# A change to a kernel

A Trainium2 kernel in Tile. Each change is traced through the code before it is run; then its result is given, and at the end why.

## The inputs

From the reference program:

~~~python
kernel_name = 'mk_flamingo_gated_d2_seqx_r4_36c070'
~~~

The reference program's inputs, by name, type and shape:

~~~text
x: float32 [8, 256, 512]
ctx_2048: float32 [8, 256, 512]
g_xattn: float32 [2]
g_ffn: float32 [2]
L0_ffn_w_gate_up: float32 [4096, 512]
L0_ffn_w_proj: float32 [512, 2048]
L1_xattn_q_w: float32 [512, 512]
L1_xattn_q_b: float32 [512]
L1_xattn_k_w: float32 [512, 512]
L1_xattn_k_b: float32 [512]
L1_xattn_v_w: float32 [512, 512]
L1_xattn_v_b: float32 [512]
L1_xattn_k_img_w: float32 [512, 512]
L1_xattn_k_img_b: float32 [512]
L1_xattn_v_img_w: float32 [512, 512]
L1_xattn_v_img_b: float32 [512]
L1_xattn_o_w: float32 [512, 512]
L1_xattn_o_b: float32 [512]
L1_xattn_norm_q_w: float32 [512]
L1_xattn_norm_k_w: float32 [512]
L1_xattn_norm_k_img_w: float32 [512]
L1_ffn_w_norm: float32 [512]
L1_ffn_w_gv: float32 [4096, 512]
L1_ffn_w_out: float32 [512, 2048]
~~~

## The kernel

This version passes the check below. Parts that the changes do not touch are left out, as marked.

~~~python
import math
from contextlib import ExitStack
import concourse.bass as bass
import concourse.tile as tile
from concourse import mybir
from concourse.masks import make_identity
from concourse._compat import with_exitstack
F32 = mybir.dt.float32
F16 = mybir.dt.float16
BF = mybir.dt.bfloat16
F8 = mybir.dt.float8e4
U8 = mybir.dt.uint8
AF = mybir.ActivationFunctionType
ALU = mybir.AluOpType
AX = mybir.AxisListType
PSUM = bass.MemoryType.PSUM
DRAM = bass.MemoryType.DRAM
P = 128
B, S, D = 8, 256, 512
NT = B * S // P
NH, HD = 16, 32
DC = D // P
HID = 4 * D
HC = HID // P
GROUP = 64
LN_EPS = 1e-5
MAGIC = 12582912.0
MIN_SCALE = 172 * 2.0**-34
QW = 1024
UP0 = 2.0**10
H0 = 2.0**-21
GATE0 = UP0 * D * 129 / 128
TOP = 60000.0
NEVER = -1e30
MP = 3
LAG = 3
AHEAD0 = 1
YB = 4
SR = 8
@with_exitstack
def flamingo_kernel(
    ctx: ExitStack,
    tc: tile.TileContext,
    x: bass.AP,
    cx: bass.AP,
    cxT: bass.AP,
    g_xattn: bass.AP,
    g_ffn: bass.AP,
    guT: bass.AP,
    projT: bass.AP,
    q_wT: bass.AP,
    k_wT: bass.AP,
    v_wT: bass.AP,
    o_wT: bass.AP,
    q_b: bass.AP,
    k_b: bass.AP,
    v_b: bass.AP,
    o_b: bass.AP,
    nq_w: bass.AP,
    nk_w: bass.AP,
    n_w: bass.AP,
# ... lines 62 to 64 left out
):
    nc = tc.nc
    xf = x.rearrange("b s d -> (b s) d")
    of = out.rearrange("b s d -> (b s) d")
    const = ctx.enter_context(tc.tile_pool(name="const", bufs=1))
    small = ctx.enter_context(tc.tile_pool(name="small", bufs=4))
    att = ctx.enter_context(tc.tile_pool(name="att", bufs=2))
    dram = ctx.enter_context(tc.tile_pool(name="dram", bufs=1, space=DRAM))
    ps = ctx.enter_context(tc.tile_pool(name="ps", bufs=1, space=PSUM))
    part_ps = {}
    def bank(tag, shape=(P, 512), dtype=F32, name=None):
        pool, n = part_ps[tag]
        return pool.tile(list(shape), dtype, tag=tag, name=name or tag, bufs=n)
    def banks(stack, name, **tags):
        pool = stack.enter_context(
            tc.tile_pool(name=name, bufs=1, space=PSUM, reuse_waits="tile")
        )
        part_ps.clear()
        part_ps.update({tag: (pool, n) for tag, n in tags.items()})
    def pair(shape, dtype=F32, name="s"):
        return ps.tile(list(shape), dtype, tag="s", name=name, bufs=2)
    xs = {}
    stage = {}
    def reach(i, n):
        assert stage.get(i, 0) == n - 1, (i, n)
        stage[i] = n
    def want(i, n):
        assert stage.get(i, 0) == n, (i, n)
    def load_x(i, pool):
        xs[i] = pool.tile([P, D], F32, tag=f"x{i}", name=f"x{i}", bufs=1)
        nc.sync.dma_start(out=xs[i], in_=xf[i * P : (i + 1) * P, :])
    gates = const.tile([P, 4], F32, name="gates")
    nc.scalar.dma_start(out=gates[:, 0:2], in_=g_xattn.partition_broadcast(P))
    nc.scalar.dma_start(out=gates[:, 2:4], in_=g_ffn.partition_broadcast(P))
    tg = const.tile([P, 4], F32, name="tg")
    nc.scalar.activation(tg, gates, AF.Tanh)
    hid = const.tile([P, 3], F32, name="hid")
    ident = const.tile([P, P], F32, name="ident")
    make_identity(nc, ident)
    ident_b = const.tile([P, P], BF, name="ident_b")
    make_identity(nc, ident_b)
    ones = const.tile([P, HD], F32, name="ones")
    nc.gpsimd.memset(ones, 1.0)
    row1 = const.tile([1, P], F32, name="row1")
    nc.gpsimd.memset(row1, 1.0)
    junk = const.tile([P, D], BF, name="junk")
    mhalf = const.tile([P, 4], F32, name="mhalf")
    nc.gpsimd.memset(mhalf, -0.5)
    blk = const.tile([P, P], BF, name="blk")
# ... lines 114 to 116 left out
    chosen = const.tile([P, DC], F32, name="chosen")
    nc.vector.tensor_reduce(
        chosen,
        ident.rearrange("p (r k g) -> p g r k", r=4, g=DC)[:, :, :, 0:MP],
        AX.XY,
        ALU.add,
    )
    sel = const.tile([P, DC, P], BF, name="sel")
    for g in range(DC):
        nc.vector.tensor_copy(sel[:, g, :], chosen[:, g : g + 1].broadcast_to([P, P]))
    pick = const.tile([P, DC, HD], F32, name="pick")
    nc.gpsimd.memset(pick, 0.0)
    for g in range(DC):
        nc.gpsimd.memset(pick[:, g, SR * g : SR * (g + 1)], 1.0)
    own = const.tile([P, HD], F32, name="own")
    nc.vector.tensor_reduce(own, ident.rearrange("p (r c) -> p c r", r=4), AX.X, ALU.add)
    def masks(name, sign, free):
        t = const.tile([P, 4, HD], F32, tag="mask_t", name="mask_t")
        nc.gpsimd.memset(t, NEVER)
        for base, step, mult in ((0, -HD, 1), (HD - 1, HD, -1)):
            nc.gpsimd.affine_select(
                out=t, in_=t, compare_op=ALU.is_ge, fill=0.0, base=base,
                pattern=[[step, 4], [0, HD]], channel_multiplier=mult,
            )
        nc.gpsimd.affine_select(
            out=t, in_=t, compare_op=ALU.is_ge, fill=0.0, base=-1,
            pattern=[[sign * HD, 4], [sign, HD]], channel_multiplier=-sign,
        )
        moving = const.tile([P, HD], F32, tag="mask_m", name="mask_m")
        nc.vector.tensor_reduce(moving, t.rearrange("p r c -> p c r"), AX.X, ALU.add)
        rest = const.tile([P, 1], F32, tag="mask_r", name="mask_r")
        nc.vector.tensor_scalar_mul(rest, own[:, free : free + 1], NEVER)
        out = const.tile([P, HD], BF, name=f"{name}_m")
        nc.vector.tensor_scalar_add(out, moving, rest)
        fixed = const.tile([P, 4, P], BF, name=f"{name}_f")
        nc.gpsimd.memset(fixed, 0.0)
        kept = slice(0, free) if free else slice(1, HD)
        for i in range(4):
            nc.vector.tensor_copy(fixed[:, i, HD * i + kept.start : HD * i + kept.stop], own[:, kept])
            far = slice(0, HD * i) if free else slice(HD * (i + 1), P)
            n = far.stop - far.start
            if n:
                nc.vector.tensor_copy(fixed[:, i, far], own[:, free : free + 1].broadcast_to([P, n]))
        return fixed, out
    mask_q = masks("mask_q", 1, HD - 1)
    mask_k = masks("mask_k", -1, 0)
    mz = []
    for k in range(2):
        mz.append(const.tile([P, 2, P], BF, name=f"mz{k}"))
        nc.gpsimd.memset(mz[k], 0.0)
    class Tensor:
        held = False
        last = None
        def kept(self, ins):
            if self.held:
                self.last = behind(ins, self.last)
            return ins
        def matmul(self, *args, **kwargs):
            return self.kept(nc.tensor.matmul(*args, **kwargs))
        def transpose(self, *args, **kwargs):
            return self.kept(nc.tensor.transpose(*args, **kwargs))
    pe = Tensor()
    exp = [None]
    def rsqrt(src, n, mult, add):
        t = small.tile([P, 4], F32, tag="rs_t", name="rs_t")
        nc.vector.tensor_scalar(t[:, :n], src, mult, add, ALU.mult, ALU.add)
        r = small.tile([P, 4], F32, tag="rs_r", name="rs_r")
        nc.gpsimd.tensor_tensor(r[:, :n], t[:, :n], mhalf[:, :n], ALU.pow)
        return r
    def moments(tiles):
        mv = small.tile([P, 2, 2], F32, tag="ln_mv", name="ln_mv")
        for i, t in enumerate(tiles):
            st = small.tile([P, 6], F32, tag="ln_st", name="ln_st")
            nc.vector.bn_stats(st, t)
            nc.vector.bn_aggr(mv[:, i, :], st)
        return mv
    def layernorm(tiles, pool, tag, square=1.0):
        n = len(tiles)
        mv = moments(tiles)
        nc.vector.tensor_scalar_mul(mv[:, :n, 0], mv[:, :n, 0], -1.0)
        r = rsqrt(mv[:, :n, 1], n, square, square * LN_EPS)
        ys = []
        for i, t in enumerate(tiles):
            y = pool.tile([P, D], F32, tag=tag, name=tag, bufs=YB)
            nc.gpsimd.tensor_scalar(y, t, mv[:, i, 0:1], r[:, i : i + 1], ALU.add, ALU.mult)
            ys.append(y)
        return ys
    def elementwise(engine, dst, a, b, op):
        (nc.vector if engine == "V" else nc.gpsimd).tensor_tensor(dst, a, b, op)
    def behind(ins, last):
        if last is not None:
            tc.add_manual_dep(
                ins.ins,
                last.ins.name,
                mybir.DependencyInfo(mybir.DependencyClass.NoSync, mybir.DependencyReason.DATA),
                reason="behind",
            )
        return ins
    class Row:
        last = None
        def matmul(self, *args, **kwargs):
            self.last = behind(pe.matmul(*args, **kwargs), self.last)
    def diagonal(s):
        return s.rearrange("p (b k) -> p b k", b=2)[:, :, 0:P]
    def masked(row, s, fixed, moving):
        for i in range(4):
            for r in HEADS:
                rows = slice(HD * r, HD * (r + 1))
                row.matmul(
                    diagonal(s[r // 2][:, r % 2, :])[:, :, HD * i : HD * (i + 1)],
                    lhsT=fixed[rows, i, :],
                    rhs=moving[rows].unsqueeze(1).broadcast_to([HD, 2, HD]),
                    start=(i == 0),
                    stop=False,
                    skip_group_check=True,
                )
    HEADS = (2, 3, 0, 1)
    def turned(srcs, dst):
        t = pair((P, 2, DC, P), name="turned")
        for i, src in enumerate(srcs):
            for c in range(DC):
                pe.transpose(t[:, i, c, :], src[:, c * P : (c + 1) * P], ident)
        nc.scalar.copy(dst.rearrange("p c (i t) -> p i c t", i=2), t)
    def linear(dst, srcT, i, w):
        for c in range(DC):
            pe.matmul(
                dst,
                lhsT=srcT[:, c, i * P : (i + 1) * P],
                rhs=w(c),
                start=(c == 0),
                stop=(c == DC - 1),
            )
    class Attention:
        n = 0
        def __init__(self, b):
            self.b = b
            self.done_steps = 0
            self.mz = mz[Attention.n % 2]
            Attention.n += 1
        def counted(self, first, steps):
            def run(f, n):
                assert self.done_steps == n, ("order", n)
                f()
                self.done_steps += 1
            return [lambda f=f, n=n: run(f, n) for n, f in enumerate(steps, first)]
        def new(self, tag, shape, dtype=F32, bufs=2):
            return att.tile([P, *shape], dtype, tag=tag, name=tag, bufs=bufs)
        def scores(self, g):
            if g == 0:
                self.nm = small.tile([P, 4, 2, DC], F32, tag="nm", name="nm", bufs=2)
# ... lines 267 to 273 left out
            for qb in range(2):
                for r in HEADS:
                    rows = slice(HD * r, HD * (r + 1))
                    row.matmul(
                        s[r // 2][:, r % 2, at[qb] : at[qb] + to[qb]],
                        lhsT=qT[rows, g, qb * P : (qb + 1) * P],
                        rhs=kT[rows, g, 0 : to[qb]],
                        start=not self.causal,
                        stop=True,
                        skip_group_check=self.causal,
                    )
            for j in (1, 0):
                nm = self.nm[:, 2 * j : 2 * j + 2, :, g]
                if self.causal:
                    for qb in range(2):
                        nc.vector.tensor_reduce(
                            nm[:, :, qb],
                            s[j][:, :, at[qb] : at[qb] + to[qb]],
                            AX.X,
                            ALU.max,
                            negate=True,
                        )
                else:
                    nc.vector.tensor_reduce(
                        nm, s[j].rearrange("p r (q k) -> p r q k", q=2), AX.X, ALU.max, negate=True
                    )
        def parts(self):
            part = self.mz.rearrange("p q (r k g) -> p k r q g", r=4, g=DC)
            rest = small.tile([P, 4, 2, DC], F32, tag="nmr", name="nmr", bufs=2)
            src = self.nm
            for k in range(MP):
                for q in range(2):
                    if k + 1 < MP:
# ... lines 307 to 311 left out
                        )
                    else:
                        nc.gpsimd.tensor_scalar(
                            part[:, k, :, q], src[:, :, q], 1.0, 0.0, ALU.mult, ALU.add
                        )
                src = rest
        def shift(self):
            t = pair((P, 2, P), BF, name="nt")
            for q in range(2):
                pe.transpose(t[:, q, :], self.mz[:, q, :], ident_b)
            self.nT = self.new("nT", [S], BF)
            nc.vector.tensor_copy(self.nT, t.rearrange("p q t -> p (q t)"))
        def exps(self, g):
            qT, kT, nT = self.qT, self.kT, self.nT
            s = [pair((P, 2, 512)) for _ in range(2)]
            at = (0, S)
            q0 = (0, P if self.causal else 0)
            row = Row()
            if self.causal:
                masked(row, s, *mask_k)
            for kb in range(2):
                w = S - q0[kb]
                for r in HEADS:
                    rows = slice(HD * r, HD * (r + 1))
                    row.matmul(
                        s[r // 2][:, r % 2, at[kb] : at[kb] + w],
                        lhsT=kT[rows, g, kb * P : (kb + 1) * P],
                        rhs=qT[rows, g, q0[kb] : S],
                        start=not self.causal,
                        stop=False,
                        skip_group_check=self.causal,
                    )
                for r in HEADS:
                    rows = slice(HD * r, HD * (r + 1))
                    row.matmul(
                        s[r // 2][:, r % 2, at[kb] : at[kb] + w],
                        lhsT=sel[rows, g, :],
                        rhs=nT[rows, q0[kb] : S],
                        start=False,
                        stop=True,
                        skip_group_check=self.causal,
                    )
            n = at[1] + S - q0[1]
            self.p = [self.new("p", [2, n], bufs=4) for _ in range(2)]
            for j in (1, 0):
                exp[0] = nc.scalar.activation(self.p[j], s[j][:, :, 0:n], AF.Exp)
            self.at, self.q0 = at, q0
        def weigh(self, g, p):
            at, q0 = self.at, self.q0
            o = bank("o", (P, 2, S))
            for k in range(2):
                for kb in range(2):
                    for r in range(4):
                        h = 4 * g + r
                        pe.matmul(
                            o[HD * r : HD * (r + 1), k, q0[kb] : S],
                            lhsT=pick[:, g, :] if k else self.v[:, kb, h * HD : (h + 1) * HD],
                            rhs=p[r // 2][:, r % 2, at[kb] : at[kb] + S - q0[kb]],
                            start=(kb == 0),
                            stop=(kb == 1),
                            skip_group_check=self.causal,
                        )
            if g == 0:
                self.oT = self.new("oT", [DC + 2, S], bufs=1)
                self.sums = self.oT[:, DC, :]
            behind = DC + (g > 0)
            nc.scalar.copy(self.oT[:, g : behind + 1 : behind - g], o)
            if g > 0:
                nc.gpsimd.tensor_tensor(self.sums, self.sums, self.oT[:, behind, :], ALU.add)
        def looks(self):
            return self.counted(
                self.nready,
                [*(lambda g=g: self.scores(g) for g in range(DC)), self.parts, self.shift],
            )
        def weighs(self):
            def exps(g):
                self.exps(g)
                ps[g] = self.p
            ps = {}
            steps = [lambda: exps(0)]
            for g in range(DC):
                if g + 1 < DC:
                    steps.append(lambda g=g: exps(g + 1))
                steps.append(lambda g=g: self.weigh(g, ps.pop(g)))
            return self.counted(self.nready + DC + 2, steps)
        def finish(self, steps):
            return self.counted(self.nready + 3 * DC + 2, steps)
    class Attention0(Attention):
        causal = True
        nready = 3
        def ready(self):
            def load():
                self.kT = self.new("kT", [DC, S])
                nc.sync.dma_start(out=self.kT, in_=cxT[self.b].rearrange("(c p) s -> p c s", p=P))
                self.v = self.new("v", [2, D])
                nc.sync.dma_start(out=self.v, in_=cx[self.b].rearrange("(k p) d -> p k d", p=P))
            def norm():
                rows = [xs[2 * self.b], xs[2 * self.b + 1]]
                self.y = layernorm(rows, att, "y", float(HD))
            def turn():
                self.qT = self.new("qT", [DC, S])
                turned(self.y, self.qT)
            return self.counted(0, [load, norm, turn])
        def done(self):
            def add():
                t = pair((P, 2, D), name="back")
                sums = bank("o", (P, 2, P), name="sums")
                for i in range(2):
                    rows = slice(i * P, (i + 1) * P)
                    for c in range(DC):
                        pe.transpose(
                            t[:, i, c * P : (c + 1) * P], self.oT[:, c, rows], ident
                        )
                    pe.transpose(sums[:, i, :], self.sums[:, rows], ident)
                inv = small.tile([P, 2, DC, 4], F32, tag="inv", name="inv", bufs=2)
                nc.vector.reciprocal(
                    inv, sums.rearrange("p i (r g e) -> p i g r e", r=4, g=DC)[:, :, :, :, 0]
                )
                for i in range(2):
                    xt = xs[2 * self.b + i]
                    w = self.oT[:, 2 * i : 2 * i + 2, :].rearrange("p c t -> p (c t)")
                    nc.vector.tensor_tensor(
                        w.rearrange("p (h c) -> p h c", h=NH),
                        t[:, i, :].rearrange("p (h c) -> p h c", h=NH),
                        inv[:, i].rearrange("p g r -> p (g r)").unsqueeze(2).broadcast_to([P, NH, HD]),
                        ALU.mult,
                    )
                    nc.vector.scalar_tensor_tensor(
                        xt, w, tg[:, 0:1], xt, ALU.mult, ALU.add
                    )
                    reach(2 * self.b + i, 1)
            return self.finish([add])
    def load_w(pool, name, wT):
        w = pool.tile([P, DC, D], F32, tag=f"w{name}", name=f"w{name}", bufs=1)
        nc.sync.dma_start(out=w, in_=wT.rearrange("(c p) o -> p c o", p=P))
        return w
    def load_row(pool, name, row, tag=None, bufs=1):
        t = pool.tile([P, D], F32, tag=tag or f"r{name}", name=f"r{name}", bufs=bufs)
        nc.scalar.dma_start(out=t, in_=row.partition_broadcast(P))
        return t
    def timeline(*jobs):
        steps = []
        for j, (a, z, job) in enumerate(jobs):
            steps += [(a + (z - a) * (n + 0.5) / len(job), j, step) for n, step in enumerate(job)]
        for _, _, step in sorted(steps, key=lambda e: e[:2]):
            step()
    def at(b, *steps):
        return [(b + n / 16, b + n / 16, [step]) for n, step in steps]
    kd1 = [dram.tile([P, DC * S], F32, name=f"kd1_{b}") for b in range(B)]
    vd1 = [dram.tile([P, 2 * D], F32, name=f"vd1_{b}") for b in range(B)]
    gvq = [[dram.tile([P, HID], U8, name=f"gvq{c}{k}") for k in range(2)] for c in range(DC)]
    outq = [dram.tile([P, 4 * D], U8, name=f"outq{c}") for c in range(4)]
    x0 = ctx.enter_context(tc.tile_pool(name="x0", bufs=1))
    w0ctx = ExitStack()
    w0p = w0ctx.enter_context(tc.tile_pool(name="w0", bufs=1))
    wpr = [w0p.tile([P, 2 * D], BF, tag=f"pr{c}", name=f"pr{c}") for c in range(HC // 2)]
    wgu = [w0p.tile([P, 2 * HID], BF, tag=f"gu{c}", name=f"gu{c}") for c in range(DC)]
    f0 = w0ctx.enter_context(tc.tile_pool(name="f0", bufs=2))
# ... lines 470 to 478 left out
    NGU = 2 * HID * DC // D
    smax = w0p.tile([P, D], BF, name="smax")
    nc.gpsimd.memset(smax, 0.0)
    def scale0():
        top = small.tile([P, 2], F32, tag="top", name="top")
        nc.vector.tensor_reduce(top[:, 0:1], smax, AX.X, ALU.max)
        t = bank("mean", (P, P), name="top_t")
        pe.transpose(t[0:1, :], top[:, 0:1], ident)
        nc.vector.tensor_reduce(top[0:1, 1:2], t[0:1, :], AX.X, ALU.max)
        nc.vector.tensor_scalar(top[0:1, 1:2], top[0:1, 1:2], GATE0 * (2 / TOP) ** 0.5, None, ALU.mult)
        nc.vector.tensor_tensor(top[0:1, 1:2], top[0:1, 1:2], top[0:1, 1:2], ALU.mult)
        t = bank("mean", (P, 1), name="top_b")
        pe.matmul(t, lhsT=row1, rhs=top[0:1, 1:2], start=True, stop=True)
        nc.vector.reciprocal(hid[:, 0:1], t)
        nc.vector.tensor_scalar(hid[:, 1:2], t, H0, None, ALU.mult)
        nc.vector.tensor_tensor(hid[:, 2:3], hid[:, 1:2], tg[:, 2:3], ALU.mult)
    ws = {}
    AHEAD = 2
    def load0(u, work):
        if u < len(units0):
            ws[u] = work.tile([P, D], F32, tag="w", name="w", bufs=3)
            nc.sync.dma_start(out=ws[u], in_=units0[u][0])
    def quantize0(u, work):
        load0(u + AHEAD, work)
        w, dst = ws.pop(u), units0[u][1]
        a, sign, s, m = (
            work.tile([P, D], BF, tag=tag, name=tag, bufs=4) for tag in ("a", "sg", "s", "m")
# ... lines 506 to 508 left out
        mean = bank("mean")
        pe.matmul(mean, lhsT=blk, rhs=a, start=True, stop=True)
        nc.scalar.copy(s, mean)
        nc.vector.tensor_scalar_max(s, s, MIN_SCALE)
# ... lines 513 to 519 left out
    def normed(src, w, bias, nw, dst, pool, tag, out2):
        st = {}
        def first(i):
            if i == 0:
                st["ss"] = small.tile([P, 2], F32, tag="ss", name="ss")
                st["t"] = []
                st["out"] = out2()
            t = pool.tile([P, D], F32, tag=tag, name="lin", bufs=YB if tag == "y" else 2)
            out = st["out"](i)
            linear(out, src(), i, w)
            nc.vector.tensor_tensor(t, out, bias(), ALU.add)
            nc.scalar.activation(junk, t, AF.Square, accum_out=st["ss"][:, i : i + 1])
            st["t"].append(t)
        def scale():
            r = rsqrt(st["ss"], 2, 1.0 / D, 1e-6)
            for i, t in enumerate(st["t"]):
                if nw is None:
                    nc.gpsimd.tensor_scalar(t, t, r[:, i : i + 1], 0.0, ALU.mult, ALU.add)
                else:
                    nc.vector.scalar_tensor_tensor(t, t, r[:, i : i + 1], nw(), ALU.mult, ALU.mult)
        def turn():
            turned(st["t"], dst())
        return [lambda: first(0), lambda: first(1), scale, turn]
    def lin_banks():
        t = [bank("lin"), None]
        def get(i):
            if t[i] is None:
                t[i] = bank("lin")
            return t[i]
        return get
    def lin_out():
        if "py" in part_ps:
            return lambda i: bank("py", name="lin")
        t = pair((P, 2, D), name="lin2")
        return lambda i: t[:, i, :]
    def keys_values(b, prep):
        st = {}
        def load():
            st["cT"] = prep.tile([P, DC, S], F32, tag="cT", name="cT", bufs=2)
            nc.sync.dma_start(out=st["cT"], in_=cxT[b].rearrange("(c p) s -> p c s", p=P))
        def new_keys():
            st["k"] = prep.tile([P, DC, S], F32, tag="k1", name="k1", bufs=1)
            return st["k"]
        def store():
            nc.sync.dma_start(out=kd1[b], in_=st["k"].rearrange("p c t -> p (c t)"))
        def values(kb):
            if kb == 0:
                st["v"] = prep.tile([P, 2, D], F32, tag="v1", name="v1", bufs=1)
            pl = bank("lin")
            linear(pl, st["cT"], kb, lambda c: wv[:, c, :])
            nc.vector.tensor_tensor(st["v"][:, kb, :], pl, rvb, ALU.add)
            if kb == 1:
                nc.sync.dma_start(out=vd1[b], in_=st["v"].rearrange("p k d -> p (k d)"))
        keys = normed(
            lambda: st["cT"], lambda c: wk[c], lambda: rkb, None, new_keys, prep, "lin", lin_banks
        )
        return [load, *keys, store, lambda: values(0), lambda: values(1)]
    att0 = [Attention0(b) for b in range(B)]
    with ExitStack() as part:
        banks(part, "ps0", o=1, mean=1, lin=2)
        prep = part.enter_context(tc.tile_pool(name="prep", bufs=1, side="right"))
        kv = [step for b in range(B) for step in keys_values(b, prep)]
        wk = [prep.tile([P, D], F32, tag=f"wk{c}", name=f"wk{c}") for c in range(DC)]
# ... lines 583 to 592 left out
        load_x(3, x0)
        a, z = att0[0], att0[1]
        timeline(
            (0.0, 0.6, [lambda u=u: quantize0(u, prep) for u in range(len(units0))]),
            (0.7, 0.7, [scale0]),
            (0.0, 0.9, kv[1:]),
            (0.02, 0.1, a.ready()),
            (0.12, 0.3, a.looks()),
            (0.3, 0.6, a.weighs()),
            (0.6, 0.65, a.done()),
            (0.4, 0.5, z.ready()),
            (0.62, 0.8, z.looks()),
            (0.85, 1.0, z.weighs()),
        )
    block = {}
    class Feed0:
        def __init__(self, b):
            self.b = b
            self.hs = {}
            self.acc = [None, None]
        def ready(self):
            def norm():
                rows = [xs[2 * self.b], xs[2 * self.b + 1]]
                want(2 * self.b, 1)
                want(2 * self.b + 1, 1)
                self.y = layernorm(rows, att, "y", UP0**-2)
            def turn():
                self.xT = f0.tile([P, 2, 2 * DC, P], F16, tag="xT", name="xT", bufs=2)
                for i, y in enumerate(self.y):
                    pp = f0.tile([P, 2, D], F16, tag="yp", name="yp", bufs=1)
                    nc.scalar.copy(pp[:, 0], y)
                    nc.vector.tensor_tensor(pp[:, 1], y, pp[:, 0], ALU.subtract)
                    nc.sync.dma_start(
                        out=self.xT[:, i], in_=pp.rearrange("p h d -> p (h d)"), transpose=True
                    )
            return [norm, turn]
        def hidden(self, i, c):
            if c == 0:
                self.acc[i] = f0.tile([P, 2, P], F32, tag="acc", name="acc", bufs=2)
            gu = bank("gu", (P, 2, 2, P))
            for k in range(2):
                for half in range(2):
                    j = k * HID + (2 * c + half) * P
                    for dc in range(DC):
                        for part in range(2):
                            pe.matmul(
                                gu[:, k, half, :],
                                lhsT=wgu[dc][:, j : j + P],
                                rhs=self.xT[:, i, part * DC + dc, :],
                                start=(dc == 0 and part == 0),
                                stop=(dc == DC - 1 and part == 1),
                            )
            h = f0.tile([P, 2, P], F32, tag="h", name="h", bufs=3)
            block["A"] = nc.scalar.activation(h, gu[:, 0], AF.Tanh, scale=0.5 / UP0)
            nc.vector.scalar_tensor_tensor(h, h, 1.0, gu[:, 0], ALU.add, ALU.mult)
            nc.vector.scalar_tensor_tensor(h, h, hid[:, 0:1], gu[:, 1], ALU.mult, ALU.mult)
            hs = f0.tile([P, 2, 2, P], F16, tag="hs", name="hs", bufs=5)
            nc.scalar.copy(hs[:, 0], h)
            elementwise("VP"[c % 2], hs[:, 1], h, hs[:, 0], ALU.subtract)
            sq = self.acc[i] if c == 0 else h
            nc.scalar.activation(sq, h, AF.Square, scale=hid[:, 1:2])
            if c > 0:
                block["P"] = nc.gpsimd.tensor_tensor(self.acc[i], self.acc[i], sq, ALU.add)
            if c == HC // 2 - 1:
                acc = self.acc[i]
                nc.gpsimd.tensor_tensor(acc[:, 0], acc[:, 0], acc[:, 1], ALU.add)
            return hs
        def project(self, c, hs):
            if c == 0:
                self.ys = bank("y")
            for half in range(2):
                for part in range(2):
                    pe.matmul(
                        self.ys,
                        lhsT=hs[:, part, half, :],
                        rhs=wpr[c][:, half * D : (half + 1) * D],
                        start=(c == 0 and half == 0 and part == 0),
                        stop=(c == HC // 2 - 1 and half == 1 and part == 1),
                    )
        def step(self, n):
            if n < HC:
                self.hs[n] = self.hidden(n // 8, n % 8)
            n -= LAG
            if n >= 0:
                self.project(n % 8, self.hs.pop(n))
                if n % 8 == 7 - AHEAD0:
                    self.factor(n // 8)
                if n % 8 == 7:
                    self.add(n // 8)
        def factor(self, i):
            ssq = bank("o", (P, 1), name="ssq")
            pe.matmul(ssq, lhsT=self.acc[i][:, 0], rhs=ones[:, 0:1], start=True, stop=True)
            r = rsqrt(ssq, 1, 1.0 / HID, 2.0**-23)
            rg = small.tile([P, 1], F32, tag="rgf", name="rgf")
            nc.vector.tensor_tensor(rg, r[:, 0:1], hid[:, 2:3], ALU.mult)
            self.rg = rg
        def add(self, i):
            xt = xs[2 * self.b + i]
            nc.vector.scalar_tensor_tensor(xt, self.ys, self.rg, xt, ALU.mult, ALU.add)
            reach(2 * self.b + i, 2)
        def chunks(self):
            return [lambda n=n: self.step(n) for n in range(HC + LAG)]
    units1 = [
        (gvT[c * P : (c + 1) * P, j : j + QW], gvq[c][j // HID][:, j % HID : j % HID + QW], 0)
        for c in range(DC)
        for j in range(0, 2 * HID, QW)
    ] + [
        (
            outT[2 * c * P : 2 * (c + 1) * P, :].rearrange("(a p) d -> p a d", p=P),
            outq[c // 2][:, (c % 2) * QW : (c % 2 + 1) * QW],
            1,
# ... lines 704 to 707 left out
    l1sum = const.tile([P, n1], F32, name="l1sum")
    winv = const.tile([P, 2], F32, name="winv")
    wscale = const.tile([P, 2], F32, name="wscale")
    def load1(u):
        src = units1[u][0]
        w = q1.tile([P, QW], F32, tag="w1", name="w1", bufs=2)
        wv = w if len(src.shape) == 2 else w.rearrange("p (a d) -> p a d", d=D)
        nc.sync.dma_start(out=wv, in_=src)
        return w
    seen = [0, 0]
    left = []
    def measure1(u):
        seen[0] += 1
        w = load1(u)
        a = q1.tile([P, QW], BF, tag="q", name="a1", bufs=2)
        behind(nc.scalar.activation(a, w, AF.Abs, accum_out=l1sum[:, u : u + 1]), block["A"])
    def scales1():
        n = 2 * HID * DC // QW
        assert seen == [n1, 0]
        sums = small.tile([P, 2], F32, tag="wsum", name="wsum")
        nc.vector.tensor_reduce(sums[:, 0:1], l1sum[:, 0:n], AX.X, ALU.add)
        nc.vector.tensor_reduce(sums[:, 1:2], l1sum[:, n:], AX.X, ALU.add)
        total = bank("gu", (P, 2), name="total")
        square = q1.tile([P, P], F32, tag="q8", name="square", bufs=2)
        nc.gpsimd.memset(square, 1.0)
        pe.matmul(total, lhsT=square, rhs=sums, start=True, stop=True)
        for k, m in enumerate((2 * HID * D, HID * D)):
            nc.vector.tensor_scalar(
# ... lines 736 to 738 left out
    def quantize1(u):
        seen[1] += 1
        assert seen[0] == n1
        w = load1(u)
        _, dst, k = units1[u]
        ins = nc.gpsimd.tensor_scalar(w, w, wscale[:, k : k + 1], MAGIC, ALU.mult, ALU.add)
        behind(ins, block["P"])
        hold1()
        q = q1.tile([P, QW], BF, tag="q", name="q1", bufs=2)
        nc.gpsimd.tensor_scalar(q, w, 1.0, -MAGIC, ALU.mult, ALU.add)
        def hold():
            q8 = q1.tile([P, QW], F8, tag="q8", name="q8", bufs=2)
            nc.vector.tensor_scalar(q8, q, 1.0, -1.0, ALU.min, ALU.max, saturate=False)
            nc.sync.dma_start(out=dst, in_=q8.bitcast(U8))
        left.append(hold)
    def hold1():
        while left:
            left.pop()()
    class Attention1(Attention):
        causal = False
        nready = 7
        def ready(self):
            def norm():
                rows = [xs[2 * self.b], xs[2 * self.b + 1]]
                want(2 * self.b, 2)
                want(2 * self.b + 1, 2)
                self.y = layernorm(rows, att, "y")
            def turn():
                self.xT = x2.tile([P, DC, S], F32, tag="xT1", name="xT1", bufs=1)
                turned(self.y, self.xT)
            def load():
                self.kT = self.new("kT", [DC, S])
                nc.sync.dma_start(out=self.kT.rearrange("p c t -> p (c t)"), in_=kd1[self.b])
                self.v = self.new("v", [2, D])
                nc.sync.dma_start(out=self.v.rearrange("p k d -> p (k d)"), in_=vd1[self.b])
            def new_queries():
                self.qT = self.new("qT", [DC, S])
                return self.qT
            queries = normed(
                lambda: self.xT, lambda c: wq[:, c, :], lambda: rqb, lambda: rnq,
                new_queries, att, "y", lin_out,
            )
            return self.counted(0, [norm, turn, load, *queries])
        def done(self):
            def invert():
                nc.vector.reciprocal(self.oT[:, DC + 1, :], self.sums)
            def divide():
                for k in range(2):
                    w = bank(("o", "py")[k], (P, 2, S), name="inv")
                    for j in range(2):
                        pe.matmul(
                            w[:, j, :],
                            lhsT=spread[:, 2 * k + j, :],
                            rhs=self.oT[:, DC + 1, :],
                            start=True,
                            stop=True,
                        )
                    cols = self.oT[:, 2 * k : 2 * k + 2, :]
                    nc.vector.tensor_tensor(cols, cols, w, ALU.mult)
            def add(i):
                xt = xs[2 * self.b + i]
                nc.gpsimd.tensor_tensor(xt, xt, rob, ALU.add)
                t = bank(("o", "py")[i], name="proj")
                linear(t, self.oT, i, lambda c: wo[:, c, :])
                nc.vector.scalar_tensor_tensor(xt, t, tg[:, 1:2], xt, ALU.mult, ALU.add)
                reach(2 * self.b + i, 3)
            return self.finish([invert, divide, lambda: add(0), lambda: add(1)])
    att1 = [Attention1(b) for b in range(B)]
    x2 = ctx.enter_context(tc.tile_pool(name="x2", bufs=1, side="right", reuse_waits="tile"))
    wq = load_w(x2, "q", q_wT)
    rqb = load_row(x2, "qb", q_b)
    rnq = load_row(x2, "nq", nq_w)
    rnk = load_row(att, "nk", nk_w, "y", YB)
    nc.vector.scalar_tensor_tensor(rnq, rnq, HD**-0.5, rnk, ALU.mult, ALU.mult)
    with ExitStack() as part:
        banks(part, "ps1", o=1, gu=2, y=1)
        q1 = part.enter_context(tc.tile_pool(name="q1", bufs=1, side="right", reuse_waits="tile"))
        feed0 = [Feed0(b) for b in range(B)]
        def rows(b):
            load_x(2 * b, x2)
            load_x(2 * b + 1, x2)
        jobs = [
            (0.5, 3.0, [lambda u=u: measure1(u) for u in range(n1)]),
            (3.05, 3.05, [scales1]),
            (3.1, 6.5, [lambda u=u: quantize1(u) for u in range(n1)]),
            (6.6, 6.6, [hold1]),
        ]
        jobs += at(0, *zip((-5.0, -4.0), feed0[0].ready()), (-4.5, *att0[1].done()))
        for b in range(B):
            jobs += at(b, *((k, step) for k, step in enumerate(feed0[b].chunks())))
            if b == 0:
                jobs += at(b, *zip((4.4, 5.4), feed0[1].ready()))
            elif b + 1 < B:
                jobs += at(b, *zip((12.4, 13.4), feed0[b + 1].ready()))
        for n, a in enumerate([*att0[2:], *att1[:2]]):
            if n < B - 2:
                jobs += at(n, (-11.0, lambda n=n: rows(n + 2)))
                jobs += at(n, *zip((-4.8, -2.4, 4.2 if n == 0 else 0.2), a.ready()))
            else:
                jobs += at(n, *zip((-9.6, -7.6, -4.8, -3.7, -2.6, -2.5, 0.2), a.ready()))
            jobs += at(n, *zip((*((5.4, 7.2) if n == 0 else (1.2, 5.2)), 9.2, 10.4, 10.8, 14.6), a.looks()))
            if a is not att1[1]:
                jobs += at(n, *zip((15.3, 18.2, 19.2, 20.2, 22.2, 23.2, 24.2, 25.2), a.weighs()))
            if n < B - 2:
                jobs += at(n, (27.7, *a.done()))
        pe.held = True
        timeline(*jobs)
    w0ctx.close()
    banks(ctx, "ps2", o=1, gu=2, py=1)
    w1p = ctx.enter_context(tc.tile_pool(name="w1", bufs=1, reuse_waits="tile"))
    wo = load_w(w1p, "o", o_wT)
    rob = load_row(w1p, "ob", o_b)
    nc.vector.tensor_scalar_mul(rob, rob, tg[:, 1:2])
    nw = load_row(w1p, "nw", n_w)
    wgv = [[w1p.tile([P, HID], F8, tag=f"gv{c}{k}", name=f"gv{c}{k}") for k in range(2)] for c in range(DC)]
    wout = [w1p.tile([P, 4, D], F8, tag=f"ou{c}", name=f"ou{c}") for c in range(4)]
    for c in range(DC):
        for k in range(2):
            nc.scalar.dma_start(out=wgv[c][k].bitcast(U8), in_=gvq[c][k])
    for c in range(4):
        nc.scalar.dma_start(out=wout[c].rearrange("p a d -> p (a d)").bitcast(U8), in_=outq[c])
    work = ctx.enter_context(tc.tile_pool(name="f1", bufs=2, reuse_waits="tile"))
    spread = w1p.tile([P, DC, P], F32, name="spread")
    for g in range(DC):
        nc.vector.tensor_copy(
            spread[:, g, :].rearrange("p (r c) -> p r c", r=4),
            ident.rearrange("p (r c) -> p r c", r=4)[:, :, SR * g : SR * g + 1].broadcast_to([P, 4, HD]),
        )
    whalf = w1p.tile([P, 1], F32, name="whalf")
    nc.vector.tensor_scalar_mul(whalf, winv[:, 0:1], 0.5)
    magic = w1p.tile([P, 1], F32, name="magic")
    nc.gpsimd.memset(magic, MAGIC)
    def scale8(amax):
        inv = small.tile([P, 1], F32, tag="s8i", name="s8i")
        nc.vector.tensor_scalar(inv, amax, 1e-5, 1.0 / 127.0, ALU.max, ALU.mult)
        sc = small.tile([P, 1], F32, tag="s8", name="s8")
        nc.vector.reciprocal(sc, inv)
        return sc, inv
    class Feed1:
        def __init__(self, i):
            self.i = i
        def ready(self):
            def norm():
                xt = xs[self.i]
                want(self.i, 3)
                mv = moments([xt])
                m, var = mv[:, 0, 0:1], mv[:, 0, 1:2]
                r = rsqrt(var, 1, 1.0, LN_EPS)[:, 0:1]
                nc.vector.tensor_scalar_mul(m, m, -1.0)
                y = work.tile([P, D], F32, tag="yr", name="yr", bufs=2)
                nc.gpsimd.tensor_scalar(y, xt, m, r, ALU.add, ALU.mult)
                v2 = small.tile([P, 1], F32, tag="v2", name="v2")
                nc.vector.scalar_tensor_tensor(v2, r, r, var, ALU.mult, ALU.mult)
                r2 = rsqrt(v2, 1, 1.0, 1e-5)[:, 0:1]
                z = work.tile([P, D], F32, tag="z", name="z", bufs=2)
                nc.gpsimd.tensor_tensor(z, y, nw, ALU.mult)
                amax = small.tile([P, 1], F32, tag="amax", name="amax")
                nc.vector.tensor_reduce(amax, z, AX.X, ALU.max, apply_absolute_value=True)
                nc.vector.tensor_tensor(amax, amax, r2, ALU.mult)
                sc, inv = scale8(amax)
                nc.vector.tensor_tensor(sc, sc, r2, ALU.mult)
                self.zq = work.tile([P, D], BF, tag="zq", name="zq", bufs=2)
                nc.vector.tensor_scalar(z, z, sc, MAGIC, ALU.mult, ALU.add)
                nc.vector.tensor_scalar_add(self.zq, z, -MAGIC)
                nc.gpsimd.tensor_scalar(y, y, tg[:, 3:4], 0.0, ALU.mult, ALU.add)
                nc.gpsimd.tensor_tensor(xt, xt, y, ALU.add)
                self.back = small.tile([P, 3], F32, tag="back", name="back")
                back = self.back
                nc.gpsimd.tensor_tensor(back[:, 0:1], inv, winv[:, 0:1], ALU.mult)
                nc.gpsimd.tensor_tensor(back[:, 1:2], inv, whalf, ALU.mult)
                nc.gpsimd.tensor_tensor(back[:, 2:3], back[:, 0:1], back[:, 1:2], ALU.mult)
            def turn():
                self.zT = work.tile([P, DC, P], BF, tag="zT", name="zT", bufs=3)
                nc.sync.dma_start(out=self.zT, in_=self.zq, transpose=True)
            return [norm, turn]
        def glu(self, k):
            if k == 0:
                self.u = work.tile([P, HID], F32, tag="u", name="u", bufs=2)
                self.amax = small.tile([P, HID // S // 2], F32, tag="umax", name="umax")
            if k % 2 == 0:
                self.gv = work.tile([P, 2, 2, S], F32, tag="gv", name="gv", bufs=2)
            gu = bank("gu", (P, 2, S))
            for half in range(2):
                for c in range(DC):
                    pe.matmul(
                        gu[:, half, :],
                        lhsT=self.zT[:, c, :],
# ... lines 926 to 930 left out
            if k % 2:
                g, v = (self.gv[:, half].rearrange("p k s -> p (k s)") for half in range(2))
                t = work.tile([P, 2 * S], F32, tag="t1", name="t1", bufs=2)
                nc.scalar.activation(t, g, AF.Tanh, scale=self.back[:, 1:2])
                nc.vector.scalar_tensor_tensor(t, t, 1.0, g, ALU.add, ALU.mult)
                cols = self.u[:, (k - 1) * S : (k + 1) * S]
# ... lines 937 to 940 left out
        def glus(self):
            return [lambda k=k: self.glu(k) for k in range(HID // S)]
        def scale(self):
            amax = small.tile([P, 1], F32, tag="amax", name="amax")
            nc.vector.tensor_reduce(amax, self.amax, AX.X, ALU.max)
            nc.vector.tensor_tensor(amax, amax, self.back[:, 2:3], ALU.mult)
            sc, self.inv = scale8(amax)
            nc.vector.tensor_tensor(sc, sc, self.back[:, 2:3], ALU.mult)
            self.uq = work.tile([P, HID], BF, tag="uq", name="uq", bufs=1)
            return sc
        def product(self, py, c):
            pe.matmul(
                py,
                lhsT=self.uT[:, c, :],
                rhs=wout[c // 4][:, c % 4, :],
                start=(c == 0),
                stop=(c == HC - 1),
            )
        def store(self, py):
            g = small.tile([P, 1], F32, tag="g3", name="g3")
            nc.vector.tensor_scalar(g, self.inv, winv[:, 1:2], tg[:, 3:4], ALU.mult, ALU.mult)
            xt, i = xs[self.i], self.i
            nc.vector.scalar_tensor_tensor(xt, py, g, xt, ALU.mult, ALU.add)
            nc.sync.dma_start(out=of[i * P : (i + 1) * P, :], in_=xt)
        def done(self):
            def quantize():
                sc = self.scale()
                for k in range(2):
                    cols = slice(k * 1024, (k + 1) * 1024)
                    u = self.u[:, cols]
                    behind(nc.scalar.activation(u, u, AF.Identity, bias=magic, scale=sc), exp[0])
                    nc.gpsimd.tensor_scalar(self.uq[:, cols], u, 1.0, -MAGIC, ALU.mult, ALU.add)
            def turn(k):
                if k == 0:
                    self.uT = work.tile([P, HC, P], BF, tag="uT", name="uT", bufs=2)
                nc.sync.dma_start(
                    out=self.uT[:, 8 * k : 8 * (k + 1), :],
                    in_=self.uq[:, 8 * k * P : 8 * (k + 1) * P],
                    transpose=True,
                )
            def project(k):
                if k == 0:
                    self.py = bank(("o", "py")[self.i % 2], name="py")
                for c in range(8 * k, 8 * (k + 1)):
                    self.product(self.py, c)
                if k:
                    self.store(self.py)
            return [quantize, *(lambda f=f, k=k: f(k) for f in (turn, project) for k in range(2))]
        def last(self):
            sc = self.scale()
            self.uT = work.tile([P, HC, P], BF, tag="uT", name="uT", bufs=2)
# ... lines 992 to 1008 left out
    jobs = []
# ... lines 1010 to 1033 left out
_PLAIN = {
# ... lines 1035 to 1046 left out
_TURNED = {
# ... lines 1048 to 1057 left out
def kernel(**inputs):
# ... lines 1059 to 1065 left out
    for name, of in (_PLAIN | _TURNED).items():
# ... lines 1067 to 1071 left out
        args[name] = nc.dram_tensor(
            f"in_{name}_dram", a.shape, _mybir.dt.from_np(a.dtype), kind="ExternalInput"
        ).ap()
    args["out"] = nc.dram_tensor("out_0_dram", (B, S, D), F32, kind="ExternalOutput").ap()
# ... lines 1076 to 1080 left out
~~~

## The check

Each version is built for the chip and then run in the instruction-level simulator with its race detector on. The run must end, and the outputs must be finite and agree with the reference within bounds. A version can fail by a data race, a semaphore race, a deadlock, NaN or inf, wrong values, a read of memory that it has not written, or a refusal by the build. The simulator fills memory that was never written with NaN and refuses most reads of bytes that still belong to an earlier tile. Tile gives a tile its slot at its first write; tiles of one tag take their slots in the order in which the code first writes them, while other ready work may be reordered; a deadlock over slots is found when the kernel is built.

## Change 1, to the kernel above

~~~diff
--- before.py
+++ after.py
@@ -34,7 +34,6 @@
 NEVER = -1e30
 MP = 3
 LAG = 3
-AHEAD0 = 1
 YB = 4
 SR = 8
 @with_exitstack
@@ -413,34 +412,37 @@
                 turned(self.y, self.qT)
             return self.counted(0, [load, norm, turn])
         def done(self):
-            def add():
-                t = pair((P, 2, D), name="back")
+            st = {}
+            def divide():
                 sums = bank("o", (P, 2, P), name="sums")
                 for i in range(2):
-                    rows = slice(i * P, (i + 1) * P)
-                    for c in range(DC):
-                        pe.transpose(
-                            t[:, i, c * P : (c + 1) * P], self.oT[:, c, rows], ident
-                        )
-                    pe.transpose(sums[:, i, :], self.sums[:, rows], ident)
-                inv = small.tile([P, 2, DC, 4], F32, tag="inv", name="inv", bufs=2)
+                    pe.transpose(sums[:, i, :], self.sums[:, i * P : (i + 1) * P], ident)
+                st["inv"] = small.tile([P, 2, DC, 4], F32, tag="inv", name="inv", bufs=2)
                 nc.vector.reciprocal(
-                    inv, sums.rearrange("p i (r g e) -> p i g r e", r=4, g=DC)[:, :, :, :, 0]
+                    st["inv"], sums.rearrange("p i (r g e) -> p i g r e", r=4, g=DC)[:, :, :, :, 0]
                 )
-                for i in range(2):
-                    xt = xs[2 * self.b + i]
-                    w = self.oT[:, 2 * i : 2 * i + 2, :].rearrange("p c t -> p (c t)")
-                    nc.vector.tensor_tensor(
-                        w.rearrange("p (h c) -> p h c", h=NH),
-                        t[:, i, :].rearrange("p (h c) -> p h c", h=NH),
-                        inv[:, i].rearrange("p g r -> p (g r)").unsqueeze(2).broadcast_to([P, NH, HD]),
-                        ALU.mult,
+            def add(i):
+                if i == 0:
+                    st["t"] = pair((P, 2, D), name="back")
+                t = st["t"]
+                for c in range(DC):
+                    pe.transpose(
+                        t[:, i, c * P : (c + 1) * P], self.oT[:, c, i * P : (i + 1) * P], ident
                     )
-                    nc.vector.scalar_tensor_tensor(
-                        xt, w, tg[:, 0:1], xt, ALU.mult, ALU.add
-                    )
-                    reach(2 * self.b + i, 1)
-            return self.finish([add])
+                if i == 0:
+                    divide()
+                inv = st["inv"]
+                xt = xs[2 * self.b + i]
+                w = att.tile([P, D], F32, tag="y", name="w", bufs=YB)
+                nc.vector.tensor_tensor(
+                    w.rearrange("p (h c) -> p h c", h=NH),
+                    t[:, i, :].rearrange("p (h c) -> p h c", h=NH),
+                    inv[:, i].rearrange("p g r -> p (g r)").unsqueeze(2).broadcast_to([P, NH, HD]),
+                    ALU.mult,
+                )
+                nc.vector.scalar_tensor_tensor(xt, w, tg[:, 0:1], xt, ALU.mult, ALU.add)
+                reach(2 * self.b + i, 1)
+            return self.finish([lambda: add(0), lambda: add(1)])
     def load_w(pool, name, wT):
         w = pool.tile([P, DC, D], F32, tag=f"w{name}", name=f"w{name}", bufs=1)
         nc.sync.dma_start(out=w, in_=wT.rearrange("(c p) o -> p c o", p=P))
@@ -674,9 +676,9 @@
                 self.hs[n] = self.hidden(n // 8, n % 8)
             n -= LAG
             if n >= 0:
+                if n % 8 == 7:
+                    self.factor(n // 8)
                 self.project(n % 8, self.hs.pop(n))
-                if n % 8 == 7 - AHEAD0:
-                    self.factor(n // 8)
                 if n % 8 == 7:
                     self.add(n // 8)
         def factor(self, i):
@@ -823,24 +825,24 @@
             (3.1, 6.5, [lambda u=u: quantize1(u) for u in range(n1)]),
             (6.6, 6.6, [hold1]),
         ]
-        jobs += at(0, *zip((-5.0, -4.0), feed0[0].ready()), (-4.5, *att0[1].done()))
+        jobs += at(0, *zip((-5.0, -4.0), feed0[0].ready()), *zip((-4.5, -4.4), att0[1].done()))
         for b in range(B):
             jobs += at(b, *((k, step) for k, step in enumerate(feed0[b].chunks())))
             if b == 0:
                 jobs += at(b, *zip((4.4, 5.4), feed0[1].ready()))
             elif b + 1 < B:
-                jobs += at(b, *zip((12.4, 13.4), feed0[b + 1].ready()))
+                jobs += at(b, *zip((11.7, 12.7), feed0[b + 1].ready()))
         for n, a in enumerate([*att0[2:], *att1[:2]]):
             if n < B - 2:
                 jobs += at(n, (-11.0, lambda n=n: rows(n + 2)))
-                jobs += at(n, *zip((-4.8, -2.4, 4.2 if n == 0 else 0.2), a.ready()))
+                jobs += at(n, *zip((-4.8, -2.4, 4.2 if n == 0 else 1.2), a.ready()))
             else:
-                jobs += at(n, *zip((-9.6, -7.6, -4.8, -3.7, -2.6, -2.5, 0.2), a.ready()))
-            jobs += at(n, *zip((*((5.4, 7.2) if n == 0 else (1.2, 5.2)), 9.2, 10.4, 10.8, 14.6), a.looks()))
+                jobs += at(n, *zip((-9.6, -7.6, -4.8, -3.7, -2.6, -2.5, 1.2), a.ready()))
+            jobs += at(n, *zip((*((5.4, 7.2) if n == 0 else (3.3, 6.2)), 9.3, 12.4, 12.6, 14.6), a.looks()))
             if a is not att1[1]:
-                jobs += at(n, *zip((15.3, 18.2, 19.2, 20.2, 22.2, 23.2, 24.2, 25.2), a.weighs()))
+                jobs += at(n, *zip((15.3, 18.2, 19.2, 20.2, 21.2, 23.2, 24.2, 25.2), a.weighs()))
             if n < B - 2:
-                jobs += at(n, (27.7, *a.done()))
+                jobs += at(n, *zip((26.6, 27.6), a.done()))
         pe.held = True
         timeline(*jobs)
     w0ctx.close()
~~~

### Trace

1. The diff in order.
 - `AHEAD0` goes. `Feed0.step` calls `factor` before `project` at `n % 8 == 7`, where it was after `project` at 6. This touches bank `o` and `small` tiles.
 - `Attention0.done` becomes two steps, `add(0)` and `add(1)`. The pair tile `back` (tag `s`, 2 slots) stays open across both. The product goes to a new `w` of tag `y` in `att`, instead of over `self.oT`.
 - `jobs`: `done` gets two times, and the feed `ready` times move to 11.7 and 12.7.
 - `jobs`: the last `ready` step moves from 0.2 to 1.2.
 - `jobs`: `looks` moves to 3.3, 6.2, 9.3, 12.4, 12.6, 14.6, and one `weighs` step moves from 22.2 to 21.2.

2. Are the step counts still right? `looks` has DC+2 = 6 steps and `weighs` has 1+3+4 = 8. For Attention0, 3+6+8 = 17 equals `nready + 3 * DC + 2`, where `finish` starts. Two steps in `finish` run as 17 and 18. Every `zip` for Attention0 matches: 3, 6, 8 and 2 entries. This closes.

3. Do the `want` assertions hold? `feed0[b + 1]` norms at b + 11.7/16. `att0[b + 1]` is n = b-1, and its `add(1)` runs at b-1 + 27.6/16 = b + 11.6/16. Stage 1 is therefore reached for both rows before they are wanted. For b = 0, `att0[1]` finishes at -4.4 and `feed0[1]` norms at 4.4. The order holds.

4. Does `factor` read a finished `acc`? `factor(i)` is written at loop index 8i+10, while the last `hidden` for i is at 8i+7. `self.acc[i][:, 0]` is already summed by `acc[:, 0], acc[:, 0], acc[:, 1]`. `self.rg` is set before `add` reads it in the same step. Bank `o` holds `ssq` only until `rsqrt` reads it on VectorE. This closes.

5. Is the new `add` legal and initialised? `t[:, i, :]` is filled by DC transposes of `self.oT[:, c, ...]` before it is read. `st["inv"]` is written in `divide()`, called at i = 0, and is used again at i = 1. `w` is SBUF F32, and `tensor_tensor` has one PSUM input, `t`, with `inv` in SBUF. That keeps the limit the Trainium skill gives under PSUM, of at most one PSUM tensor input for a VectorE instruction. The product no longer overwrites `oT`, so `add(1)` still transposes unmodified values for c = 2, 3. Values are sound.

6. `back` now stays open between two steps. What falls between them in part 0? `a.done()` runs at 0.6 + 0.05·0.25 = 0.6125 and at 0.6375. The first step of `z.looks` is at 0.62 + 0.18·0.5/6 = 0.635, which lies inside. A `turned` from `kv` also lies inside: job index 43, at 0.6214, is list entry 44, and 44 % 8 = 4 is a turn. The scores pair needs the slot of `back`, which frees only after `add(1)`. Here `pe.held` is still False, so nothing chains the transposes of `add(1)` behind the blocked score matmul. They are ready work and may go first. No certain cycle here.

7. The same question in part 1, where `pe.held = True`. Every `pe.matmul` and `pe.transpose` is then put behind the previous one by `self.last = behind(ins, self.last)`. An open tag `s` tile whose remaining PE writes come later must not have a `scores` or `exps` step, which needs both slots, written in between. `add(0)` to `add(1)` spans 26.6 to 27.6 of n.
 - For n+1 this is 10.6 to 11.6: `looks` has 9.3 and 12.4, and `weighs` starts at 15.3.
 - For n+2 it is -5.4 to -4.4: only -4.8, a load without PE work (`load` in both classes).
 - For the opening, -4.5 to -4.4 is empty.
 This window is clear.

8. Does any other tag `s` tile stay open over two steps? `normed` does it for Attention1. `first(0)` runs `st["out"] = out2()`, and `lin_out` takes `t = pair((P, 2, D), name="lin2")`, because `"py" in part_ps` is false under `banks(part, "ps1", o=1, gu=2, y=1)`. `first(0)` writes `t[:, 0, :]` and `first(1)` writes `t[:, 1, :]`; the tile is released only after the VectorE add in `first(1)`. The Attention1 `ready` times map to norm -9.6, turn -7.6, load -4.8, first(0) -3.7, first(1) -2.6, scale -2.5, turn 1.2.

9. What is written between -3.7 and -2.6 of n = 6, which is `att1[0]`? In units of n = 5 this is 12.3 to 13.4. n = 5 is `att0[7]`, whose `looks` times are now 3.3, 6.2, 9.3, 12.4, 12.6, 14.6. The fourth step is `scores(3)`: 5 + 12.4/16 = 5.775, after first(0) at 5.76875 and before first(1) at 5.8375. It was at 10.4 before, outside the window. The feed `ready` steps at 12.4 and 13.4 used no PE.

10. Does `scores(3)` really need both slots? The allocation is in left-out lines, but the printed body writes `s[r // 2][:, r % 2, ...]` over all `HEADS`, and both `s[1]` and `s[0]` are then reduced. `exps` shows the same layout as two `pair((P, 2, 512))`. Each is 4 KiB per partition, two banks. The two `s` slots take 4 banks and o, gu, y take 1+2+1, so all 8 PSUM banks are used. No other banks remain for these tiles.

11. Follow the slots. `lin2` is first written at 12.3 and holds one slot. At 12.4 the heads come in order 2, 3, 0, 1, so `s[1]` takes the other slot. The first write of `s[0]` needs a third.
 - `s[1]` cannot free first: its reduce is written after all of the row's matmuls, and its later matmuls (`masked` for i = 1..3, and `qb` = 0 and 1) are chained behind the first matmul into `s[0]`.
 - `lin2` frees only after `linear` in `first(1)`, which `pe.held` places behind every matmul of `scores(3)`.
 - `s[0]` therefore waits for `lin2`, `lin2` waits for `first(1)`, and `first(1)` waits behind `s[0]`. The cycle does not depend on timing.

12. The pattern repeats for n = 7 against n = 6, where `att1[0]` also has `scores(3)` at 12.4. The moved `weigh(1)` at 21.2 is harmless: p has 4 slots, and exps(2) at 20.2 follows weigh(0) at 19.2.

13. Weighing: the rewritten `done`, `factor` and counts hold up. The retimed `scores(3)` falls inside the open life of `lin2` with PE order pinned, giving a certain slot cycle that the build should report. It precedes any simulation. The forecast is a deadlock.

Verdict before the run: it deadlocks (chance of passing: 5 in 100).

### Result

The version deadlocked.

~~~text
DeadlockException: Deadlock detected!
Tile kT_10571 (needed by I-10572, InstDMACopy from kernel.py::773) is waiting for a slot of tag 'kT' (without tag= or offset=, a tile's tag is its name) of pool 'att' (bufs=2); all of that tag's slots are held by kT_8060, kT_9342.
Tile v_10573 (needed by I-10574, InstDMACopy from kernel.py::775) is waiting for a slot of tag 'v' (without tag= or offset=, a tile's tag is its name) of pool 'att' (bufs=2); all of that tag's slots are held by v_8062, v_9344.
Tile s_9432 (needed by I-9436, InstMatmult from kernel.py::174) is waiting for a slot of tag 's' (without tag= or offset=, a tile's tag is its name) of pool 'ps' (bufs=2); all of that tag's slots are held by lin2_9424, s_9433.
Tile w1_9889 (needed by I-9890, InstDMACopy from kernel.py::717) is waiting for a slot of tag 'w1' (without tag= or offset=, a tile's tag is its name) of pool 'q1' (bufs=2); all of that tag's slots are held by w1_9541, w1_9731.
If the tiles on a line above must be live at the same time, raise bufs= for their tag or give some of them another tag.
  line 1078, in kernel: with _tile.TileContext(nc, schedule_with_timeline_sim=True) as tc:
~~~

## Trying a fix

Steps 8 to 11 found this fault. `s_9432` is the score tile that gets no slot; `lin2_9424` and its partner `s_9433` hold both of tag `s`. The `kT`, `v` and `w1` lines are consequences. `scores(3)` must be written before `first(0)` opens `lin2`.

~~~diff
--- before.py
+++ after.py
@@ -839,5 +839,5 @@
             else:
                 jobs += at(n, *zip((-9.6, -7.6, -4.8, -3.7, -2.6, -2.5, 1.2), a.ready()))
-            jobs += at(n, *zip((*((5.4, 7.2) if n == 0 else (3.3, 6.2)), 9.3, 12.4, 12.6, 14.6), a.looks()))
+            jobs += at(n, *zip((*((5.4, 7.2) if n == 0 else (3.3, 6.2)), 9.3, 12.2, 12.6, 14.6), a.looks()))
             if a is not att1[1]:
                 jobs += at(n, *zip((15.3, 18.2, 19.2, 20.2, 21.2, 23.2, 24.2, 25.2), a.weighs()))
~~~

At 12.2 the scores come after `add(1)` at 11.6 and before `first(0)` at 12.3, so neither `back` nor `lin2` is open around them, for n = 5 and n = 6 alike. `parts` stays later at 12.6. Counts and space are unchanged. By the printed times tag `y` needs at most its four slots. A second fault behind this one, likely in the left-out last part, remains possible but has no printed sign. Chance of passing: 88 in 100.

The patched version passed the check.

The pass confirms that the slot cycle is gone and that no second fault shows; it does not test n = 5 and n = 6 separately, and the patched version was not run on a chip. The patch cures the fault for the check. It gives up only the place 12.4 for `scores(3)`, in every `looks` of this part. By the printed times, `first(0)` could instead have been moved after 12.4.

## Why change 1 failed

The rule is that, with PE order pinned, a step that needs both slots of tag `s` must not be written while a tile of that tag waits for a later PE write. It follows from `bufs=2` in `pair`, from `pe.held = True` and from the build message. Before the change, 10.4 lay before `first(0)` at 12.3, in the units of the job before it.

On a chip. The build stops while the instructions are being ordered, so no program exists and nothing reaches a chip.

The trace in hindsight. The forecast of a deadlock was right. Steps 8 to 11 decided it and hold. Step 5 names the wrong slices: the old product at i = 0 went over `self.oT[:, 0:2, :]`, so c = 0, 1 are what the new `w` keeps intact for `add(1)`, not c = 2, 3; its conclusion stands. Step 10 rested partly on left-out lines, the head of `scores`; the message bears its reading out, since `s_9432` waits while its partner `s_9433` holds a slot. Step 6 left "No certain cycle here" for `back` in part 0: the message lists no `back` tile, and the patched version keeps that split and passes. Step 12's repeat for n = 7 against n = 6 follows from the same times, but the message does not show it separately; the patched version moves `scores(3)` for both.

To carry over. When steps are retimed under a pinned PE order, list every tile of a two-slot tag that one step opens and a later step still writes on the PE, and check that no step needing both slots is now written between them, the unchanged steps of the next job included.
